# A change to a kernel

A Trainium2 kernel in raw Bass. Each change is traced through the code before it is run; then its result is given, and at the end why.

## The inputs

From the reference program:

~~~python
kernel_name = 'mk_adaln_d2_jaxref_r8_7bc368'
~~~

The reference program's inputs, by name, type and shape:

~~~text
L0_attn_hidden_states: float32 [1, 2048, 128]
L0_attn_q_w: float32 [1024, 128]
L0_attn_k_w: float32 [256, 128]
L0_attn_v_w: float32 [256, 128]
L0_attn_o_w: float32 [128, 1024]
L0_attn_dw_r: float32 [128, 1, 7]
L0_attn_pw_r: float32 [128, 128]
L0_attn_dw_i: float32 [128, 1, 7]
L0_attn_pw_i: float32 [128, 128]
L0_attn_gate_w: float32 [128, 128]
L0_attn_alpha_raw: float32 [1]
L0_ffn_w1_w: float32 [512, 128]
L0_ffn_w1_s: float32 [512]
L0_ffn_w2_w: float32 [512, 128]
L0_ffn_w2_s: float32 [512]
L0_ffn_h1_w: float32 [512, 512]
L0_ffn_h1_s: float32 [512]
L0_ffn_h2_w: float32 [512, 512]
L0_ffn_h2_s: float32 [512]
L0_ffn_w3_w: float32 [128, 512]
L0_ffn_w3_s: float32 [128]
L0_c: float32 [1, 128]
L0_wmod: float32 [128, 768]
L1_attn_qkv_w: float32 [384, 128]
L1_attn_qkv_b: float32 [384]
L1_attn_fc_w: float32 [128, 128]
L1_attn_fc_b: float32 [128]
L1_ffn_rw1: float32 [128, 512]
L1_ffn_rb1: float32 [512]
L1_ffn_rw2: float32 [512, 8]
L1_ffn_rb2: float32 [8]
L1_ffn_W1: float32 [8, 128, 512]
L1_ffn_b1: float32 [8, 512]
L1_ffn_W2: float32 [8, 512, 128]
L1_ffn_b2: float32 [8, 128]
L1_c: float32 [1, 128]
L1_wmod: float32 [128, 768]
~~~

## The kernel

This version passes the check below. Parts that the changes do not touch are left out, as marked.

~~~python
from collections import namedtuple
from contextlib import ExitStack
import numpy as np
import concourse.bass as bass
from concourse import mybir
F32 = mybir.dt.float32
F32R = mybir.dt.float32r
BF16 = mybir.dt.bfloat16
I32 = mybir.dt.int32
ALU = mybir.AluOpType
ACT = mybir.ActivationFunctionType
AX = mybir.AxisListType.X
# ... lines 13 to 22 left out
HEADS, KV, HD = 16, 4, 64
FF = 512
FB = FF // P
# ... lines 26 to 32 left out
CONSTS = [("ident", 128), ("before", 64), ("ones", 128), ("lo_q", 1), ("lo_k", 1), ("one_rows", 1)]
MODS = [("c", 2), ("wmod0", 768), ("wmod1", 768), ("dft", 4 * M), ("idft", 128), ("mask_row", 128),
        ("mask_col", 512)]
SPECTRAL = [("qw", 1024), ("kw", 256), ("vw", 256), ("ow", 1024), ("dw_r", KS), ("dw_i", KS), ("pw_r", 128),
            ("pw_i", 128), ("gate_w", 128), ("alpha", 1)]
FFN = [("w1", 512), ("w2", 512), ("h1", 2048), ("h2", 2048), ("w3", 512), ("s1", 4), ("s2", 4), ("hs1", 4),
       ("hs2", 4), ("s3", 1)]
ATTN = [("kw1", 512), ("qw1", 512), ("vw1", H1 * VW), ("vb1", H1 * VW), ("kb1", HG), ("qb1", HG), ("fc", 128),
        ("fcb", 1)]
MOE = [("rw1", 512), ("rb1", 4), ("rw2", 32), ("rb2", 8), ("ew1", EXP * FF), ("eb1", EXP * FB),
       ("ew2", EXP * FF), ("eb2", 128)]
ROUTER = [("rw1", 512), ("rb1", 4), ("rw2", 32), ("rb2", 8), ("eb2", 128), ("eb1", EXP * FB)]
# ... lines 45 to 54 left out
x2_ready kq_ready kq_hi kq_full kq_done v_ones vbias_step vbias_ready v_ready v_copied q_filled busy_done bank_ready bank_read rows_read m_top m_step
first_filled mrow_in st_ready exp_done pv_ready u_copied u_zero u_rcp z_scaled oT_ready oT_copied fc_ready
gains_made x_biased aux_ready zero_set buf_zero index_made index_real moe_consts row_made row_twin rh_ready rh_copied
sc_ready sc_part rw2_ready sc_read pick_step picked gate_exp gate_step prod_made place_ready placed slot_ready sent count_ready tab_step b1_step y_scaled
# ... lines 59 to 61 left out
def adaln_pair(nc, x_in, consts_in, mods_in, spectral_in, ffn_in, attn_in, moe_in, out):
    with ExitStack() as ctx:
        def sb(name, shape, dt=F32, where=ctx, side=None):
            return where.enter_context(nc.sbuf_tensor(name, shape, dt, side=side))
        sem = namedtuple("Semaphores", SEMS)(*[ctx.enter_context(nc.semaphore(n)) for n in SEMS])
        ps = ctx.enter_context(nc.psum_tensor("ps", [P, 8, 512], F32))
# ... lines 68 to 71 left out
        CW = sb("CW", [P, width(CONSTS)])
# ... lines 73 to 105 left out
        index = sb("index", [P, 257], I32)
# ... lines 107 to 111 left out
        with l0:
            FW = sb("FW", [P, width(FFN)], where=l0)
            spectral = ExitStack()
            with spectral:
                DW = sb("DW", [P, width(MODS)], where=spectral)
                SW = sb("SW", [P, width(SPECTRAL)], where=spectral)
# ... lines 118 to 154 left out
        rh = sb("rh", [P, 2, FB, 512], side="right")
# ... lines 156 to 162 left out
        partT = sb("partT", [P, 512], side="right")
# ... lines 164 to 224 left out
        cw, dw_, sw, fw, aw, mw = (columns(t, p) for t, p in ((CW, CONSTS), (DW, MODS), (SW, SPECTRAL), (FW, FFN),
# ... lines 226 to 229 left out
        def bank(n):
            return ps[:, n, :]
# ... lines 232 to 243 left out
        for s in range(256):
# ... lines 245 to 248 left out
            if s % 16 == turn_kt and s > 16:
                turns.append(("turn", s // 16))
            if s % 16 == rows_kt and s < 240:
                turns.append(("rows", s // 16 + 1))
        turns.append(("turn", 16))
        turn_at = {t: i for i, t in enumerate(turns)}
        last_nat = max(turn_at[t] for t in turns if t[0] == "nat")
        last_k = 4 * (256 - LEAD + 1)
        def score(n):
            return bank((4, 5, 7)[n % 3] if n < last_k else (3, 4, 5, 7)[n % 4])
        w_in = (sem.w_in0, sem.w_in1, sem.w_in2, sem.w_in3, sem.w_in4)
        read_in = (sem.read_in0, sem.read_in1, sem.read_in2, sem.read_in3, sem.read_in4)
        added = (sem.added0, sem.added1)
        tiles_read = [(TILES + 4 - n) // 5 for n in range(5)]
        row_at, choice_at, tile_at, base_at, lower_at, limit_at = 0, 32, 34, 57, 65, 193
        w1_at = width(MOE[:4])
        b1_at, w2_at, b2_at = width(MOE[:5]), width(MOE[:6]), width(MOE[:7])
        experts = moe_in[:, w1_at:w1_at + 2 * (w2_at - w1_at)].rearrange("p (k c) -> p k c", k=2)
        def turned_bank(k, b):
            return ((1, 2, 6, 7), (1, 2, 3, 0))[k - 1][b]
        def up_bank(fb):
            return bank((0, 1, 4, 5)[fb])
        def turn_bank(*what):
            if what == ("turn", 16):
                return 4
            at = turn_at[what]
            return 2 * (at % 2) if at <= last_nat else at % 2
# ... lines 276 to 293 stand in the diff
        def wait_turn(engine, *what):
            at = turn_at[what]
            behind = at - 2 if at <= last_nat else at - 1
            if behind >= 0:
                engine.wait_ge(sem.bank_read, reads[behind])
                if turns[behind][0] == "rows":
                    engine.wait_ge(sem.rows_read, turns[behind][1] + 1)
        stacks = [(0, 0, tb) for tb in range(TB - 1)] + [(1, 0, 0), (0, 0, TB - 1)] + [(0, 1, tb) for tb in range(TB)] \
            + [(1, hg, 0) for hg in range(1, HG)] + [(0, hg, tb) for hg in range(2, HG) for tb in range(TB)] \
            + [(1, hg, tb) for hg in range(HG) for tb in range(1, TB)]
        early = 5
        items = [("stack", n) for n in range(20)] + [("value", u) for u in range(NT // 2)] \
            + [("stack", n) for n in range(20, len(stacks))]
        item_at = {item: i for i, item in enumerate(items)}
        def between(part_):
            total = len(items) - early
            return items[early + total * part_ // (2 * LEAD):early + total * (part_ + 1) // (2 * LEAD)]
        def item_bank(*what):
            return 4 + item_at[what] % 4
        def wait_item_bank(engine, *what):
            if item_at[what] >= 4:
                kind, n = items[item_at[what] - 4]
                if kind == "value":
                    engine.wait_ge(sem.v_copied, n + 1)
                elif n < early:
                    engine.wait_ge(sem.kq_done, n + 1)
# ... lines 320 to 323 left out
        def norm_no(k, t):
            return 1 + [m == k and a <= t < b for m, a, b in norms].index(True)
        def table_no(k, t):
            return 1 + [m == k and a <= t < b for m, a, b in by_table].index(True)
# ... lines 328 to 390 left out
        def _(pool):
# ... lines 392 to 394 left out
            pool.iota(index[:, row_at:row_at + 2 * NT], [[TOK, 2], [1, NT]], base=-2 * TOK, channel_multiplier=NT) \
                .then_inc(sem.index_made, 1)
            pool.iota(index[:, choice_at:choice_at + 2], [[1, 2]], base=0, channel_multiplier=0).then_inc(sem.index_made, 1)
            pool.iota(index[:, tile_at:tile_at + TILES], [[1, TILES]], base=0, channel_multiplier=0).then_inc(sem.index_made, 1)
            pool.iota(index[:, limit_at:limit_at + 64], [[TOK, EXP], [SLOTS, 8]], base=0, channel_multiplier=0).then_inc(sem.index_made, 1)
            pool.iota(index[:, base_at:base_at + EXP], [[TOK, EXP]], base=0, channel_multiplier=0).then_inc(sem.index_made, 1)
            pool.iota(index[:, lower_at:lower_at + P], [[1, P]], base=0, channel_multiplier=-1).then_inc(sem.index_made, 1)
            pool.wait_ge(sem.index_made, 6)
            pool.tensor_copy(index_f[:, :], index[:, :]).then_inc(sem.index_real, 1)
# ... lines 404 to 466 left out
            pool.tensor_tensor(fcg[:, :], aw["fc"], gb[:, 2, :], ALU.mult).then_inc(sem.gains_made, 1)
# ... lines 468 to 475 left out
            for grp in range(1, 16):
# ... lines 477 to 479 left out
                if grp == 13:
                    pool.wait_ge(sem.moe_in, 48)
                    pool.tensor_copy(rw1_[0][:, :], mw["rw1"]).then_inc(sem.weight_split, 1)
                    pool.memset(rw2p[:, :, :], 0.0).then_inc(sem.rw2_ready, 1)
                    pool.wait_ge(sem.weight_split, 6)
                    pool.tensor_tensor(rw1_[1][:, :], mw["rw1"], rw1_[0][:, :].bitcast(F32), ALU.subtract).then_inc(sem.weight_split, 1)
                    pool.wait_ge(sem.rw2_ready, 1)
                    pool.tensor_copy(rw2p[:, :, 0:EXP], mw["rw2"].rearrange("p (f e) -> p f e", e=EXP)).then_inc(sem.rw2_ready, 1)
# ... lines 488 to 507 left out
        def _(act):
# ... lines 509 to 519 left out
            def ln_out(k, b):
                act.wait_ge(sem.zT_ready, TB * (k - 1) + b + 1)
                at = turned_bank(k, b)
                act.activation(hT[:, 512 * b:512 * b + 512], bank(at), ACT.Identity,
                               bias=modv[:, 3 * k:3 * k + 1], scale=cv[:, k:k + 1]).then_inc(sem.hT_ready, 1)
                if k != 2:
                    first = (hT0 if k == 1 else hT1)[0]
                    act.activation(first[:, 512 * b:512 * b + 512], bank(at), ACT.Identity,
                                   bias=modv[:, 3 * k:3 * k + 1], scale=cv[:, k:k + 1]) \
# ... lines 529 to 539 left out
            for n in range(4):
                act.wait_ge(sem.qkv_ready, n + 1)
                act.activation(QT[:, 2 * n:2 * n + 2, :], bank(4 + n).rearrange("p (b n) -> p b n", b=2),
                               ACT.Copy).then_inc(sem.q_copied, 1)
            act.wait_ge(sem.qkv_ready, 5)
            act.wait_ge(sem.zero_set, 2)
            for half in range(2):
                rows = slice(64 * half, 64 * half + 64)
                act.activation(Kp[rows, :, half::2, :],
                               ps[rows, 0, :].rearrange("p (j r n) -> p r j n", j=2, r=2), ACT.Copy) \
                   .then_inc(sem.kv_copied, 1)
            act.wait_ge(sem.qkv_ready, 6)
            act.activation(Vl[:, :, :], bank(1).rearrange("p (r n) -> p r n", r=2), ACT.Copy) \
# ... lines 553 to 555 left out
            def low_exp(i):
# ... lines 557 to 559 left out
                for b in range(G4):
                    act.activation(Pn[:, i % 4, b, :], ps[:, low_bank[i % 4], b * P:b * P + P], ACT.Exp,
                                   bias=sneg[:, i % 4, b:b + 1], scale=float(HD) ** -0.5,
# ... lines 563 to 565 left out
            for i, (ri, j) in enumerate(groups):
                act.wait_ge(sem.pT_ready, i + 1)
                act.activation(PT[:, i % 2, :], bank(2 + i % 2), ACT.Copy).then_inc(sem.pT_copied, 1)
# ... lines 569 to 572 left out
                act.activation(OT[rows, 4 * (j // 2):4 * (j // 2) + 4, ri, :],
                               ps[rows, 2 + i % 2, :].rearrange("p (b n) -> p b n", b=4), ACT.Copy) \
# ... lines 575 to 578 left out
            for b in range(4):
                act.wait_ge(sem.yT_ready, b + 1)
                act.activation(YT[:, 4 * b:4 * b + 4, :], tiles4(bank(1 + b)), ACT.Copy).then_inc(sem.yT_copied, 1)
# ... lines 582 to 586 left out
            def ffn_gates(tb, then=None):
                def first_part(fb):
                    act.wait_ge(sem.af_ready, 4 * tb + fb + 1)
                    act.activation(act_a[0][:, fb, :], af[:, fb % 2, :], ACT.Copy).then_inc(sem.ah_ready, 1)
# ... lines 591 to 599 left out
            def gains():
                act.wait_ge(sem.bcast_ready, 5)
                act.activation(gb[:, 0:4, :], ps[:, 7, :].rearrange("p (n d) -> p n d", n=4), ACT.Copy).then_inc(sem.bcast_copied, 1)
                act.activation(gb[:, 4, :], ps[:, 6, 0:P], ACT.Copy).then_inc(sem.bcast_copied, 1)
            def split_h2():
                act.activation(h2_[0][:, :], fw["h2"], ACT.Copy).then_inc(sem.weight_split, 1)
# ... lines 606 to 639 left out
            def stack(n):
# ... lines 641 to 644 left out
                act.activation(hi[:, n % 4, :], bank(item_bank("stack", n)), ACT.Identity, bias=(kb_lo, qb_lo)[kq][:, hg:hg + 1],
                               scale=cw[("lo_k", "lo_q")[kq]]).then_inc(sem.kq_hi, 1)
                if n >= early:
                    act.activation(full[:, n % 4, :], bank(item_bank("stack", n)), ACT.Identity,
                                   bias=(kb_one, aw["qb1"])[kq][:, hg:hg + 1]).then_inc(sem.kq_full, 1)
            def value_tiles(u):
# ... lines 651 to 653 left out
                act.activation(V[:, 2 * u:2 * u + 2, :].rearrange("p t (h w) -> p t h w", w=VW)[:, :, :, 0:D1],
                               bank(item_bank("value", u)).rearrange("p (t h w) -> p t h w", t=2, w=VW)[:, :, :, 0:D1],
                               ACT.Copy).then_inc(sem.v_copied, 1)
            def copy_max_rows(grp):
# ... lines 658 to 660 left out
                act.activation(mT[:, :], ps[0:8, turn_bank("rows", grp), :], ACT.Copy).then_inc(sem.rows_read, 1)
            def exps(s):
                if s % 16 == (rows_kt + 1) % 16 and 0 < s < 240:
                    copy_max_rows(s // 16 + 1)
                for g in range(G4):
                    if s % 16 == 2 and g == 0 and s > 16:
                        act.wait_ge(sem.pv_ready, 16 * (s // 16))
                        act.activation(U[:, :], bank(6), ACT.Copy).then_inc(sem.u_copied, 1)
                    n = 4 * s + g
                    if g == 0:
                        if due(s - 3):
                            act.wait_ge(sem.pv_ready, s - 3)
                    act.wait_ge(sem.st_ready, n + 1)
                    act.activation(probs[:, 4 * ((s + 2) % 4) + g, :], score(n), ACT.Exp, scale=SCALE1) \
                       .then_inc(sem.exp_done, 1)
            for n in range(4):
                stack(n)
            ln_out(2, 3)
            for n in range(4, early):
                stack(n)
            act.activation(idle_s[:, 3:4], cw["ones"][:, 0:1], ACT.Exp).then_inc(sem.tables, 1)
            for part_ in range(2 * LEAD):
                for kind, n in between(part_):
                    (stack if kind == "stack" else value_tiles)(n)
                if part_ == 37:
                    copy_max_rows(0)
            for s in range(256):
                if s == 2:
                    act.wait_ge(sem.kq_done, len(stacks))
                exps(s)
# ... lines 691 to 712 stand in the diff
                    act.wait_ge(sem.gl_ready, i - 1)
                act.activation(gh[:, i % 2, :], ps[:, 6 + i % 2, 0:SLOTS], ACT.Identity, bias=modv[:, 9:10], scale=cv[:, 3:4]) \
                   .then_inc(sem.gh_ready, 1)
                if i > 1:
                    act.wait_ge(sem.eh_ready, 4 * (i - 1))
                act.activation(ghh[:, i % 2, :], ps[:, 6 + i % 2, 0:SLOTS], ACT.Identity, bias=modv[:, 9:10], scale=cv[:, 3:4]) \
                   .then_inc(sem.hh_ready, 1)
            def hidden(i):
                if i == 0:
                    act.wait_ge(sem.b1_step, 3)
                if i > 1:
                    act.wait_ge(sem.ey_ready, i - 1)
                for fb in range(FB):
                    act.wait_ge(sem.eh_ready, 4 * i + fb + 1)
                    act.activation(eh[:, i % 2, fb, :], up_bank(fb)[:, 0:SLOTS], ACT.Relu, bias=b1[:, i, fb:fb + 1]) \
                       .then_inc(sem.eh_copied, 1)
            modulate(0)
            modulate(1)
            hidden(0)
            for i in range(TILES):
                if i + 1 < TILES:
                    hidden(i + 1)
                if i + 2 < TILES:
                    modulate(i + 2)
                if i == 3:
                    act.wait_ge(sem.gate_step, 2)
                    act.activation(gate[:, :, :], sc[:, :, :], ACT.Exp).then_inc(sem.gate_exp, 1)
            for tb in range(TB):
# ... lines 741 to 743 left out
                act.activation(gtT[:, tb % 2, :], ps[0:8, 6 + tb % 2, :], ACT.Copy).then_inc(sem.gtT_copied, 1)
# ... lines 745 to 750 left out
        def _(pe):
# ... lines 752 to 824 left out
            pe.matmul(ps[:, 3, 0:1], aw["fc"], vcol[:, :], start=True, stop=True).then_inc(sem.vbias_ready, 1)
# ... lines 826 to 953 left out
            def turn_outputs(grp):
                pe.wait_ge(sem.u_copied, grp)
                wait_turn(pe, "turn", grp)
                for qt in range(4):
                    last = pe.transpose(ps[:, turn_bank("turn", grp), qt * P:qt * P + P], U[:, qt * P:qt * P + P], ident)
# ... lines 959 to 980 left out
                    last = pe.matmul(bank(4 + i % 2), Ks[:, 0, 0:P], Ks[:, 0, 0:512], start=True, stop=True)
                return last
            def keep_warm():
                pe.matmul(bank(2), Ks[64:96, 0, 0:P], Ks[64:96, 0, 0:512], start=True, stop=True)
            def heads(b):
                if 0 < b < 3:
                    pe.wait_ge(sem.oT_copied, b)
                elif b == 3:
                    pe.wait_ge(sem.bank_read, reads[-1])
                for i in range(4):
                    last = pe.transpose(ps[:, head_bank(b), i * P:i * P + P], z[:, 4 * b + i, :], ident)
                last.then_inc(sem.oT_ready, 1)
            def fc(b):
                pe.wait_ge(sem.oT_copied, b + 1)
                pe.wait_ge(sem.gains_made, 1)
                if b == 1:
                    pe.wait_ge(sem.rows_read, 16)
                if 0 < b < 3:
                    pe.wait_ge(sem.aux_ready, b)
                for i in range(4):
                    last = pe.matmul(ps[:, fc_bank(b), i * P:i * P + P], OnT[:, b % 2, i * P:i * P + P], fcg[:, :],
                                     start=True, stop=True)
                last.then_inc(sem.fc_ready, 1)
            def turn_z(b):
                pe.wait_ge(sem.ln_z, rows_made(3, 4 * b + 3))
                if b == 0:
# ... lines 1007 to 1026 stand in the diff
                pe.wait_ge(sem.rh_copied, 5 * tb + 4)
                pe.wait_ge(sem.rw2_ready, 2)
                for fb in range(FB):
                    last = pe.matmul(ps[32 * fb:32 * fb + 32, part_bank(tb), :], rw2p[:, fb, :], rh[:, tb % 2, fb, :],
                                     start=True, stop=True, skip_group_check=True)
                last.then_inc(sem.sc_part, 1)
            def router_scores(tb):
                pe.wait_ge(sem.rh_copied, 5 * tb + 5)
                pe.wait_ge(sem.moe_consts, 3)
                if tb:
                    pe.wait_ge(sem.prod_made, tb)
                else:
                    pe.wait_ge(sem.aux_ready, 3)
                for qt in range(4):
                    last = pe.matmul(ps[:, last_turn, qt * EXP:qt * EXP + EXP], partT[:, qt * P:qt * P + P], sel[:, :],
                                     start=True, stop=True)
                last.then_inc(sem.sc_ready, 1)
            def places(tb):
                pe.wait_ge(sem.sc_read, tb + 1)
                pe.wait_ge(sem.picked, 4 * tb + 1)
                to = ps[:, last_turn, 0:4 * EXP].rearrange("p (q e) -> p q e", e=EXP)
                pe.matmul(to, lower[:, :], picks[:, 4 * tb:4 * tb + 4, :], start=True, stop=False, skip_group_check=True)
                pe.wait_ge(sem.picked, 4 * tb + 4)
                pe.matmul(to, cw["ones"], upto[:, 4 * tb:4 * tb + 4, :], start=False, stop=True,
# ... lines 1051 to 1057 stand in the diff
                if stage == "heads":
                    heads(b)
                elif stage == "fc":
                    fc(b)
                elif stage == "turn_z":
                    turn_z(b)
                elif stage == "router":
                    router(b, tail[n][2])
                elif stage == "scores_turned":
                    scores_turned(b)
                elif stage == "scores":
                    router_scores(b)
                else:
                    places(b)
            def step(s):
                hg, kt = s // 16 % 4, s % 16
                if kt == 0:
                    pe.wait_ge(sem.mrow_in, 32 * (s // 16 + 1))
                def scores(g):
                    n = 4 * s + g
                    if n == last_k:
                        pe.wait_ge(sem.bank_read, reads[last_nat])
                    if n >= last_k + 3:
                        pe.wait_ge(sem.exp_done, n - 3)
                    elif due(n - 2):
                        pe.wait_ge(sem.exp_done, n - 2)
                    rows = slice(32 * g, 32 * g + 32)
                    pe.matmul(score(n), Ks[rows, hg, kt * P:kt * P + P], Qb[rows, hg, :],
                              start=True, stop=True).then_inc(sem.st_ready, 1)
                scores(0)
                if 0 < s <= 256 - LEAD:
                    nat(s - 1 + LEAD, 1)
                scores(1)
# ... lines 1091 to 1098 left out
                scores(2)
                if s < 256 - LEAD:
                    nat(s + LEAD, 0)
                scores(3)
# ... lines 1103 to 1106 left out
                elif s == 1:
# ... lines 1108 to 1115 left out
                    max_rows(s // 16 + 1)
            for n in range(early):
                if n == 2:
                    pe.wait_ge(sem.w3_scaled, TB)
                if n == 4:
                    unread(0, 1)
                    z_transposes(2, 3)
                pe.wait_ge(sem.hT_ready, TB + 1 + stacks[n][2])
                stack(n)
            pe.wait_ge(sem.hT_ready, TB * 2)
            unread(0, 3)
            pe.wait_ge(sem.kq_done, early)
            for k in range(LEAD):
                for half in range(2):
                    nat(k, half)
                    for kind, n in between(2 * k + half):
                        (stack if kind == "stack" else value_tiles)(n)
                if k == 18:
                    max_rows(0)
            pe.wait_ge(sem.kq_full, len(stacks) - 3 - early)
            unread(item_bank("stack", len(stacks) - 4), 3)
            pe.wait_ge(sem.kq_full, len(stacks) - early)
            pe.wait_ge(sem.v_copied, NT // 2)
            keep_busy(2)
            for s in range(256):
                step(s)
# ... lines 1142 to 1164 stand in the diff
            pe.wait_ge(sem.picked, NT)
            pe.matmul(ps[:, 2, 0:EXP], cw["ones"], upto[:, NT, :], start=True, stop=True).then_inc(sem.count_ready, 1)
            def turn_gates(tb):
                pe.wait_ge(sem.gate_step, 5)
                if tb > 1:
                    pe.wait_ge(sem.gtT_copied, tb - 1)
                else:
                    pe.wait_ge(sem.hh_ready, TILES)
                    pe.wait_ge(sem.gh_ready, TILES)
                for qt in range(4):
                    last = pe.transpose(ps[0:8, 6 + tb % 2, qt * P:qt * P + P], gate[:, 4 * tb + qt, :], ident)
                last.then_inc(sem.gtT_ready, 1)
            def bias_sums(tb):
                pe.wait_ge(sem.gtT_copied, tb + 1)
                pe.wait_ge(sem.moe_consts, 2)
                pe.wait_ge(sem.eh_copied, 4 * TILES)
                if tb > 1:
                    pe.wait_ge(sem.base_ready, tb - 1)
                for qt in range(4):
                    last = pe.matmul(ps[:, 4 + tb % 2, qt * P:qt * P + P], gtT[:, tb % 2, qt * P:qt * P + P], eb2g[:, :],
                                     start=True, stop=True)
                last.then_inc(sem.b2_ready, 1)
            pe.wait_ge(sem.tab_step, 1)
            unread(3, 4)
            pe.wait_ge(sem.w1_lo, 1)
            unread(3, 5)
# ... lines 1191 to 1218 left out
            pe.wait_ge(sem.rh_copied, 5 * TB)
# ... lines 1220 to 1237 left out
        def _(dve):
# ... lines 1239 to 1255 left out
            def normal(k, first, last):
                for t in range(first, last):
                    to = z[:, t, :] if k < 3 else zx[:, t, 0, 0:P]
                    dve.tensor_scalar(to, x[:, t, :], mv[:, t, 0:1], rstd[:, t:t + 1],
                                      ALU.subtract, ALU.mult).then_inc(sem.ln_z, 1)
            def ln(k):
                variance(k)
                inverse(k)
                normal(k, 0, NT)
# ... lines 1265 to 1414 left out
            normal(1, 0, 4)
# ... lines 1416 to 1460 left out
            normal(1, 4, 8)
            ffn_b(0, (lambda: normal(1, 8, 12), lambda: normal(1, 12, 16), lambda: second_parts(1)))
# ... lines 1463 to 1477 left out
            normal(2, 0, 12)
# ... lines 1479 to 1483 left out
            normal(2, 12, NT)
            def maxima(k, pair):
                at = turn_bank("nat", k, pair)
                dve.wait_ge(sem.bank_ready, turn_at["nat", k, pair] + 1)
                dve.tensor_reduce(mx[:, k // 16 % 2, k % 16 // 4, k % 4, 2 * pair:2 * pair + 2], ps[:, at:at + 2, :],
                                  AX, ALU.max).then_inc(sem.bank_read, 1)
            def maximum(grp):
                dve.wait_ge(sem.bank_read, turn_read("nat", 16 * grp + 15, 1))
# ... lines 1492 to 1496 left out
            def normalise(grp):
                dve.wait_ge(sem.bank_read, turn_read("turn", grp) - 1)
                dve.wait_ge(sem.bank_ready, turn_at["turn", grp] + 1)
                turned = bank(turn_bank("turn", grp)).rearrange("p (q g w) -> p q g w", q=4, g=G4)
# ... lines 1501 to 1504 left out
                dve.tensor_tensor(to, turned[:, :, :, 0:D1], wide(rden[:, :, :], [P, 4, G4, D1], 3), ALU.mult) \
                   .then_inc(sem.bank_read, 1)
# ... lines 1507 to 1538 left out
            dve.tensor_tensor(eb2g[:, :], mw["eb2"][0:EXP, :], gb[0:EXP, 1, :], ALU.mult).then_inc(sem.moe_consts, 1)
# ... lines 1540 to 1546 left out
            def residual(b):
                dve.wait_ge(sem.fc_ready, b + 1)
                dve.wait_ge(sem.x_biased, b + 1)
                xt = x[:, 4 * b:4 * b + 4, :]
                dve.tensor_tensor(xt, tiles4(bank(fc_bank(b))), xt, ALU.add).then_inc(sem.aux_ready, 1)
            def block_stats(b):
                dve.wait_ge(sem.aux_ready, b + 1)
                ln_stats(3, b)
# ... lines 1555 to 1557 left out
                dve.tensor_scalar(root[:, 0, 0:w_], mv[:, first:last, 1], 1e-5, None, ALU.add).then_inc(sem.root_step, 1)
                dve.tensor_scalar(root[:, 1, 0:w_], mv[:, first:last, 1], 1e-5, -0.5, ALU.add, ALU.mult).then_inc(sem.root_step, 1)
                dve.wait_ge(sem.root_step, at + 2)
                dve.tensor_scalar(y.bitcast(I32), root[:, 0, 0:w_].bitcast(I32), -0.5, 1597463007.0, ALU.mult, ALU.add) \
                   .then_inc(sem.root_step, 1)
                for n in range(3):
                    dve.wait_ge(sem.root_step, at + 3 + 3 * n)
                    dve.tensor_tensor(root[:, 2, 0:w_], y, y, ALU.mult).then_inc(sem.root_step, 1)
                    dve.wait_ge(sem.root_step, at + 4 + 3 * n)
                    dve.tensor_tensor(root[:, 2, 0:w_], root[:, 2, 0:w_], root[:, 1, 0:w_], ALU.mult).then_inc(sem.root_step, 1)
                    dve.wait_ge(sem.root_step, at + 5 + 3 * n)
                    dve.scalar_tensor_tensor(out=y, in0=root[:, 2, 0:w_], scalar=1.5, in1=y, op0=ALU.add, op1=ALU.mult) \
                       .then_inc(sem.root_step if n < 2 else sem.ln_z, 1)
                dve.wait_ge(sem.ln_z, rows_made(3, first) - 1)
            def twin(b):
                dve.wait_ge(sem.ln_z, rows_made(3, 4 * b + 3))
                dve.tensor_copy(zx[:, 4 * b:4 * b + 4, 1, 0:P], zx[:, 4 * b:4 * b + 4, 0, 0:P]).then_inc(sem.row_twin, 1)
            def modulated(b):
                dve.wait_ge(sem.zT_ready, TB * 2 + b + 1)
                dve.tensor_scalar(hT[:, 512 * b:512 * b + 512], bank(first_turn), cv[:, 3:4], modv[:, 9:10], ALU.mult, ALU.add) \
                   .then_inc(sem.hT_ready, 1)
            def both_parts(b):
                block = slice(512 * b, 512 * b + 512)
                dve.wait_ge(sem.hT_ready, TB * 2 + b + 1)
                dve.tensor_copy(hT1[0][:, block], hT[:, block]).then_inc(sem.hT_first, 1)
                dve.wait_ge(sem.hT_first, TB + b + 1)
# ... lines 1584 to 1589 stand in the diff
            def parts_copied(tb):
                if tb:
                    dve.wait_ge(sem.sc_ready, tb)
                dve.wait_ge(sem.sc_part, tb + 1)
                dve.tensor_copy(partT[:, :], bank(part_bank(tb))).then_inc(sem.rh_copied, 1)
            def biased(tb):
                mine = cols(tb, 4)
                dve.wait_ge(sem.sc_ready, tb + 1)
                dve.tensor_tensor(sc[:, mine, :], ps[:, last_turn, 0:4 * EXP].rearrange("p (q e) -> p q e", e=EXP),
                                  wide(mw["rb2"], [P, 4, EXP], 1), ALU.add).then_inc(sem.sc_read, 1)
            def compared(tb):
                at, ranks, mine = 7 * tb, [P, 4, EXP, EXP], cols(tb, 4)
                dve.wait_ge(sem.sc_read, tb + 1)
                other, own = wide(sc[:, mine, :], ranks, 2), wide(sc[:, mine, :], ranks, 3)
                dve.tensor_tensor(cmp[:, :, :, :], other, own, ALU.is_gt).then_inc(sem.pick_step, 1)
                dve.tensor_tensor(tie[:, :, :, :], other, own, ALU.is_equal).then_inc(sem.pick_step, 1)
                dve.wait_ge(sem.pick_step, at + 2)
                earlier = wide(cw["before"].rearrange("p (e j) -> p e j", e=EXP), ranks, 1)
                dve.tensor_tensor(tie[:, :, :, :], tie[:, :, :, :], earlier, ALU.mult).then_inc(sem.pick_step, 1)
                dve.wait_ge(sem.pick_step, at + 3)
                dve.tensor_tensor(cmp[:, :, :, :], cmp[:, :, :, :], tie[:, :, :, :], ALU.add).then_inc(sem.pick_step, 1)
            def ranked(tb):
                at, mine = 7 * tb, cols(tb, 4)
                dve.wait_ge(sem.pick_step, at + 4)
                dve.tensor_reduce(rank[:, :, :], cmp[:, :, :, :], AX, ALU.add).then_inc(sem.pick_step, 1)
                dve.wait_ge(sem.pick_step, at + 5)
                dve.tensor_scalar(picks[:, mine, :], rank[:, :, :], 2.0, None, ALU.is_lt).then_inc(sem.pick_step, 1)
                for q in range(4):
                    if q:
                        dve.wait_ge(sem.picked, 4 * tb + q)
                    else:
                        dve.wait_ge(sem.pick_step, at + 6)
                        dve.wait_ge(sem.picked, 4 * tb)
                    dve.tensor_tensor(upto[:, 4 * tb + q + 1, :], upto[:, 4 * tb + q, :], picks[:, 4 * tb + q, :], ALU.add) \
                       .then_inc(sem.picked, 1)
                dve.tensor_tensor(chosen[:, mine, :, :], wide(rank[:, :, :], [P, 4, 2, EXP], 2),
                                  index_f[:, choice_at:choice_at + 2].unsqueeze(1).unsqueeze(3).broadcast_to([P, 4, 2, EXP]),
                                  ALU.is_equal).then_inc(sem.pick_step, 1)
            def slots(tb):
                mine = cols(tb, 4)
                dve.wait_ge(sem.pick_step, 7 * (tb + 1))
                dve.wait_ge(sem.place_ready, tb + 1)
                to = ps[:, last_turn, 0:4 * EXP].rearrange("p (q e) -> p q e", e=EXP)
                dve.tensor_tensor(prod[:, :, :, :], chosen[:, mine, :, :], wide(to, [P, 4, 2, EXP], 2), ALU.mult).then_inc(sem.prod_made, 1)
                dve.wait_ge(sem.prod_made, tb + 1)
                dve.tensor_reduce(slot_f[:, :, :], prod[:, :, :, :], AX, ALU.add).then_inc(sem.placed, 1)
                dve.wait_ge(sem.placed, tb + 1)
                dve.tensor_copy(slot[:, mine, :], slot_f[:, :, :]).then_inc(sem.slot_ready, 1)
            turned(0)
            residual(0)
            block_stats(0)
# ... lines 1641 to 1656 stand in the diff
            relu(0, 3)
            parts_copied(0)
            modulated(1)
            both_parts(1)
            biased(0)
            normal(3, 8, 12)
            relu(1, 0)
            relu(1, 1)
# ... lines 1665 to 1695 stand in the diff
            ranked(3)
            slots(3)
            dve.wait_ge(sem.count_ready, 1)
            dve.tensor_tensor(over[:, :, :], wide(ps[:, 2, 0:EXP], [P, EXP, 8], 2),
                              index_f[:, limit_at:limit_at + 64].rearrange("p (e j) -> p e j", j=8), ALU.is_gt).then_inc(sem.tab_step, 1)
            dve.wait_ge(sem.tab_step, 1)
            dve.tensor_reduce(tiles_of[:, :], over[:, :, :], AX, ALU.add).then_inc(sem.tab_step, 1)
            dve.wait_ge(sem.tab_step, 2)
            dve.tensor_tensor(tri[:, :, :], wide(tiles_of[:, :], [P, EXP, EXP], 1),
                              cw["before"].rearrange("p (e j) -> p e j", e=EXP), ALU.mult).then_inc(sem.tab_step, 1)
            dve.wait_ge(sem.tab_step, 3)
            dve.tensor_reduce(starts[:, :], tri[:, :, :], AX, ALU.add).then_inc(sem.tab_step, 1)
            dve.wait_ge(sem.tab_step, 4)
            dve.tensor_tensor(ends[:, :], starts[:, :], tiles_of[:, :], ALU.add).then_inc(sem.tab_step, 1)
            dve.wait_ge(sem.tab_step, 5)
            numbers = index_f[:, tile_at:tile_at + TILES]
            dve.tensor_tensor(past[:, :, :], wide(ends[:, :], [P, TILES, EXP], 1), wide(numbers, [P, TILES, EXP], 2),
                              ALU.is_le).then_inc(sem.tab_step, 1)
            dve.wait_ge(sem.tab_step, 6)
            dve.tensor_reduce(expert_f[:, :], past[:, :, :], AX, ALU.add).then_inc(sem.tab_step, 1)
            dve.tensor_tensor(past_tiles[:, :, :], past[:, :, :], wide(tiles_of[:, :], [P, TILES, EXP], 1), ALU.mult) \
               .then_inc(sem.tab_step, 1)
            dve.wait_ge(sem.tab_step, 8)
            dve.tensor_reduce(first_f[:, :], past_tiles[:, :, :], AX, ALU.add).then_inc(sem.tab_step, 1)
            dve.wait_ge(sem.tab_step, 9)
            dve.tensor_tensor(first_f[:, :], numbers, first_f[:, :], ALU.subtract).then_inc(sem.tab_step, 1)
# ... lines 1722 to 1742 left out
            def b1_table():
# ... lines 1744 to 1747 left out
                dve.tensor_tensor(b1_parts[:, :, :, :], wide(own_expert[:, :, :], [P, TILES, FB, EXP], 2),
                                  wide(mw["eb1"].rearrange("p (e f) -> p f e", f=FB), [P, TILES, FB, EXP], 1), ALU.mult).then_inc(sem.b1_step, 1)
                dve.wait_ge(sem.b1_step, 2)
                dve.tensor_reduce(b1[:, :, :], b1_parts[:, :, :, :], AX, ALU.add).then_inc(sem.b1_step, 1)
            def gates(part_):
# ... lines 1753 to 1756 left out
                elif part_ == 1:
# ... lines 1758 to 1761 left out
                elif part_ == 2:
# ... lines 1763 to 1766 left out
                elif part_ == 3:
# ... lines 1768 to 1778 left out
            for i in range(TILES):
# ... lines 1780 to 1788 left out
                if i in (2, 5, 6, 7, 8):
                    gates((2, 5, 6, 7, 8).index(i))
# ... lines 1791 to 1827 left out
        "before": np.tile(np.tril(np.ones((EXP, EXP)), -1).reshape(1, -1), (P, 1)),
# ... lines 1829 to 1840 left out
def kernel(**inputs):
# ... lines 1842 to 1868 left out
    attn = {
# ... lines 1870 to 1872 left out
        "qb1": _stack(qkv_b[:, 0]).T, "fc": i["L1_attn_fc_w"].T, "fcb": _columns(i["L1_attn_fc_b"]),
    }
    moe = {
        "rw1": i["L1_ffn_rw1"], "rb1": _columns(i["L1_ffn_rb1"]), "rw2": _blocks(i["L1_ffn_rw2"]),
# ... lines 1877 to 1892 left out
~~~

## The check

Each version is built for the chip and then run in the instruction-level simulator with its race detector on. The run must end, and the outputs must be finite and agree with the reference within bounds. A version can fail by a data race, a semaphore race, a deadlock, NaN or inf, wrong values, a read of memory that it has not written, or a refusal by the build. The simulator fills memory that was never written with NaN and refuses most reads of bytes that still belong to an earlier tile. The race detector takes semaphore waits and drains, with what follows from them, as order. Queue order serves between TensorE's matmuls and transposes, except in the row-tile case below; on another engine it does not order a compute instruction's write after an earlier compute instruction's read, whatever the distance. It also counts as data races, when nothing orders them, two engines on one PSUM bank and 32-partition quadrant, reads included; two matmuls from different row tiles of one tiling mode into one bank and quadrant; and two Pool instructions in which different Q7 cores both read or both write the same 16 partitions, the cores being counted from each operand's start partition. A wait on an engine's compute instruction covers its earlier compute instructions. Most reads of SBUF or PSUM bytes last written under another tensor's name are refused, padding included.

## Change 1, to the kernel above

~~~diff
--- before.py
+++ after.py
@@ -276,18 +276,21 @@
         first_turn = turn_bank("turn", 15)
         last_turn = 1 - first_turn
         def rh_bank(tb, fb):
-            return (6, 4, 5, 7)[fb] if tb == 3 else (2, first_turn)[fb % 2]
+            if tb == 3:
+                return (6, 4, 5, 7)[fb]
+            return (2, first_turn)[tb and fb % 2]
         def part_bank(tb):
             return 6 if tb == 3 else 2
         def head_bank(b):
             return 5 if b == 3 else first_turn
         def fc_bank(b):
             return (2, last_turn, last_turn, 7)[b]
-        tail = (("heads", 0), None, ("fc", 0), ("heads", 1), None, ("fc", 1), ("heads", 2), None, ("fc", 2), None,
-                ("turn_z", 0), None, None, None, ("router", 0, 0), ("router", 0, 1), None, ("router", 0, 2), None,
-                ("router", 0, 3), None, ("scores_turned", 0), ("turn_z", 1), None, ("scores", 0), None,
-                ("router", 1, 0), ("router", 1, 1), None, ("router", 1, 2), None, ("places", 0), ("router", 1, 3),
-                None, ("scores_turned", 1), ("turn_z", 2), None, None, ("scores", 1), None)
+        tail = (("heads", 0), ("fc", 0), ("heads", 1), None, ("fc", 1), ("heads", 2), None, ("turn_z", 0), ("fc", 2),
+                None, ("router", 0, 0), None, ("router", 0, 1), None, ("router", 0, 2), None, ("router", 0, 3),
+                ("turn_z", 1), ("scores_turned", 0), None, ("scores", 0), ("router", 1, 0), ("router", 1, 1), None,
+                ("router", 1, 2), ("places", 0), ("router", 1, 3), None, ("scores_turned", 1), ("turn_z", 2), None,
+                ("scores", 1), None, ("router", 2, 0), ("router", 2, 1), ("places", 1), ("router", 2, 2),
+                ("router", 2, 3), None, ("scores_turned", 2))
         reads = [sum(t[0] != "rows" for t in turns[:i + 1]) for i in range(len(turns))]
         def turn_read(*what):
             return reads[turn_at[what]]
@@ -691,22 +694,17 @@
             act.wait_ge(sem.pv_ready, 256)
             act.activation(U[:, :], bank(6), ACT.Copy).then_inc(sem.u_copied, 1)
             act.activation(idle_s[:, 0:1], cw["ones"][:, 0:1], ACT.Sqrt).then_inc(sem.tables, 1)
-            def relu(tb, fb):
-                act.wait_ge(sem.rh_ready, 4 * tb + fb + 1)
-                act.activation(rh[:, tb % 2, fb, :], bank(rh_bank(tb, fb)), ACT.Relu, bias=mw["rb1"][:, fb:fb + 1]) \
-                   .then_inc(sem.rh_copied, 1)
-            act.wait_ge(sem.sc_part, 1)
-            for fb in range(FB):
-                relu(2, fb)
             ln_std(3, 12)
-            act.wait_ge(sem.sc_part, 3)
-            act.wait_ge(sem.sc_ready, 2)
-            act.activation(partT[:, :], bank(part_bank(2)), ACT.Copy).then_inc(sem.rh_copied, 1)
             act.wait_ge(sem.zT_ready, TB * 3)
             act.activation(hT[:, 512 * 3:512 * 4], bank(first_turn), ACT.Identity, bias=modv[:, 9:10], scale=cv[:, 3:4]) \
                .then_inc(sem.hT_ready, 1)
+            act.wait_ge(sem.sc_part, 2)
             for fb in range(FB):
-                relu(3, fb)
+                act.wait_ge(sem.rh_ready, 13 + fb)
+                if fb == 0:
+                    act.wait_ge(sem.rh_copied, 15)
+                act.activation(rh[:, 1, fb, :], bank(rh_bank(3, fb)), ACT.Relu, bias=mw["rb1"][:, fb:fb + 1]) \
+                   .then_inc(sem.rh_copied, 1)
             def modulate(i):
                 act.wait_ge(sem.gT_ready, i + 1)
                 if i > 1:
@@ -1007,20 +1005,20 @@
                     pe.wait_ge(sem.oT_copied, 3)
                 elif b == 1:
                     pe.wait_ge(sem.bank_read, turn_read("turn", 15))
-                if 0 < b:
-                    pe.wait_ge(sem.rh_copied, 5 * b - 1)
+                elif b == 2:
+                    pe.wait_ge(sem.rh_copied, 9)
                 for i in range(4):
                     last = pe.transpose(ps[:, first_turn, i * P:i * P + P], zx[:, 4 * b + i, 0, 0:P], ident)
                 last.then_inc(sem.zT_ready, 1)
             def router(tb, fb):
                 pe.wait_ge(sem.weight_split, 7)
                 pe.wait_ge(sem.hT_second, TB + tb + 1)
-                if tb < 3 and fb > 1:
+                if tb == 0 and fb:
+                    pe.wait_ge(sem.rh_copied, fb)
+                elif tb < 3 and fb > 1:
                     pe.wait_ge(sem.rh_copied, 5 * tb + fb - 1)
                 elif tb and fb == 0:
                     pe.wait_ge(sem.rh_copied, 5 * tb)
-                elif tb == 0 and fb == 1:
-                    pe.wait_ge(sem.bank_read, turn_read("turn", 15))
                 three(bank(rh_bank(tb, fb)), both(rw1_, every, slice(fb * P, fb * P + P)), both(hT1, every, cols(tb, 512)),
                       True, True).then_inc(sem.rh_ready, 1)
             def scores_turned(tb):
@@ -1051,7 +1049,7 @@
                           skip_group_check=True).then_inc(sem.place_ready, 1)
             def ahead(n):
                 if tail[n] is None:
-                    if n == 1 or 5 < n < 14:
+                    if 5 < n < tail.index(("router", 0, 0)):
                         keep_warm()
                     return
                 stage, b = tail[n][0:2]
@@ -1142,23 +1140,15 @@
             for s in (254, 255):
                 for half in range(2):
                     values(s, half)
-            router(2, 0)
+            router_scores(2)
             turn_outputs(16)
-            places(1)
             heads(3)
-            router(2, 1)
             fc(3)
-            router(2, 2)
-            router(2, 3)
-            scores_turned(2)
             pe.wait_ge(sem.rh_copied, 14)
             turn_z(3)
-            router_scores(2)
-            router(3, 0)
-            router(3, 1)
             places(2)
-            router(3, 2)
-            router(3, 3)
+            for fb in range(FB):
+                router(3, fb)
             scores_turned(3)
             router_scores(3)
             places(3)
@@ -1584,6 +1574,8 @@
                 dve.tensor_tensor(hT1[1][:, block], hT[:, block], hT1[0][:, block].bitcast(F32), ALU.subtract) \
                    .then_inc(sem.hT_second, 1)
             def relu(tb, fb):
+                if tb > 1 and fb == 0:
+                    dve.wait_ge(sem.sc_part, tb - 1)
                 dve.wait_ge(sem.rh_ready, 4 * tb + fb + 1)
                 dve.tensor_scalar(rh[:, tb % 2, fb, :], bank(rh_bank(tb, fb)), mw["rb1"][:, fb:fb + 1], 0.0, ALU.add, ALU.max) \
                    .then_inc(sem.rh_copied, 1)
@@ -1641,16 +1633,16 @@
             turned(1)
             root_inverse(0, 4, 0)
             residual(1)
+            normal(3, 0, 4)
             turned(2)
-            normal(3, 0, 4)
-            residual(2)
-            block_stats(1)
             modulated(0)
             both_parts(0)
+            residual(2)
+            relu(0, 0)
+            block_stats(1)
+            relu(0, 1)
             block_stats(2)
             normalise(15)
-            relu(0, 0)
-            relu(0, 1)
             root_inverse(4, 12, 11)
             relu(0, 2)
             normal(3, 4, 8)
@@ -1665,31 +1657,36 @@
             compared(0)
             ranked(0)
             relu(1, 2)
+            slots(0)
             twin(0)
             relu(1, 3)
-            slots(0)
-            twin(1)
             parts_copied(1)
             modulated(2)
             both_parts(2)
-            twin(2)
             biased(1)
             compared(1)
             ranked(1)
+            relu(2, 0)
+            relu(2, 1)
+            slots(1)
+            twin(1)
+            relu(2, 2)
+            relu(2, 3)
+            twin(2)
+            parts_copied(2)
             normalise(16)
-            slots(1)
+            biased(2)
             turned(3)
+            compared(2)
             residual(3)
             block_stats(3)
             variance(3, 12)
             inverse(3, 12)
             normal(3, 12, 16)
-            biased(2)
-            compared(2)
+            ranked(2)
             both_parts(3)
-            ranked(2)
+            slots(2)
             twin(3)
-            slots(2)
             parts_copied(3)
             biased(3)
             compared(3)
~~~

### Trace

1. Diff inventory.
 - `rh_bank`: for tb 0 every fb goes to bank 2; tb 1 and 2 keep `(2, first_turn)`; tb 3 is unchanged.
 - `tail`: new PE order, with block 2's router inside the loop.
 - ACT: block 2 ReLUs and its `partT` copy are removed. Block 3 ReLUs stay, with waits on `sc_part` 2 and `rh_copied` 15.
 - `turn_z` and `router`: changed waits on `rh_copied` and `bank_read`.
 - `ahead`: keep_warm range changes.
 - PE epilogue: reordered.
 - DVE `relu`: gains a `sc_part` wait for tb > 1.
 - DVE sequence: reordered.

2. Length of `tail`. The old tuple has 40 entries. The new one has 9 through ("fc", 2), 17 through ("router", 0, 3), 24 through the None after ("router", 1, 1), 31 through the None after ("turn_z", 2), and 40 at ("scores_turned", 2). The hidden call sites of `ahead` therefore still cover it. `tail.index(("router", 0, 0))` is 10.

3. Opening: heads(0), fc(0), heads(1), None, fc(1), heads(2), None, turn_z(0), fc(2). Each heads b > 0 waits `oT_copied` b, so `first_turn` has been read. fc(1) waits `aux_ready` 1 and `rows_read` 16; fc(2) waits `aux_ready` 2, so residual(1) has read `last_turn`. DVE runs turned(0), residual(0), block_stats(0), turned(1), root_inverse, residual(1), normal(3,0,4), turned(2), modulated(0), both_parts(0), residual(2). turn_z(0) needs `oT_copied` 3 and the first four rows, both produced before modulated(0). residual(2) needs fc(2), which PE issues without needing modulated(0). No cycle.

4. keep_warm writes bank 2 at n = 6 and 9. Could it meet residual(0) reading fc(0) there? fc(1) at n = 4 waited `aux_ready` 1, so that read is over. The old n = 1 call would now follow fc(0) directly, but n = 1 is fc(0) itself and the range starts at 6. router(0,0) at n = 10 follows on the same queue.

5. Turn 15 uses `first_turn`; its call site is left out. In the passing code turn_z(0) at n = 10 does not wait for normalise(15), while router(0,1) at n = 15 does, so turn_outputs(15) lies after n = 10 and before n = 15. The new turn_z(0) is at 7. Does modulated(0) finish reading before turn 15 overwrites it? router(0,0) at n = 10 waits `hT_second` TB+1, incremented by both_parts(0) after modulated(0). So that closes for any place after n = 10. turn_z(1) at n = 17 waits `bank_read` for turn 15, which is issued by then.

6. Could DVE and PE stall around normalise(15)? DVE order is relu(0,0), block_stats(1), relu(0,1), block_stats(2), normalise(15). router(0,1) at 12 waits `rh_copied` 1 and router(0,2) at 14 waits 2; both come before normalise(15). Only router(0,3) at 16 waits 3, from relu(0,2) after normalise(15), and turn 15 is issued before n = 15. No cycle.

7. Block 0 in one bank: router(0,fb) waits `rh_copied` fb, so relu(0,fb-1) has read bank 2. scores_turned(0) at 18 waits 4, then writes bank 2. `parts_copied(0)` makes 5. turn_z(1) no longer waits `rh_copied`; no block 0 ReLU reads `first_turn` now, since `(2, first_turn)[tb and fb % 2]` gives index 0. Its rows come from normal(3,4,8), which precedes relu(0,3). Closed.

8. Block 1: router(1,0) waits 5, so bank 2 is read. router(1,1) writes `first_turn`, last read by modulated(1), which `hT_second` TB+2 covers. fb 2 waits 6 and fb 3 waits 7, the relu values for fb 0 and 1. places(0) at 25 needs `picked` 4 from ranked(0), and ranked(0) precedes relu(1,2) on DVE, whose router is at 24. slots(0) needs places(0) at 25, relu(1,3) needs router at 26, parts_copied(1) needs 28. The orders agree. turn_z(2) waits 9, so relu(1,3) has read `first_turn`.

9. Block 2: scores(1) at 31 needs `rh_copied` 10 and `prod_made` 1; both are done before biased(1). router(2,0) waits 10. router(2,1) follows modulated(2) through `hT_second` TB+3. places(1) at 35 needs ranked(1), which is before relu(2,0). DVE then takes relu(2,0), relu(2,1), slots(1), twin(1), relu(2,2), relu(2,3). Routers (2,2) and (2,3) wait 11 and 12, from the first two ReLUs. scores_turned(2) waits 14; parts_copied(2) makes 15. `rh[:, 0]` is overwritten by relu(2,0) after `sc_part` 1, so PE's block 0 read is over.

10. Epilogue: router_scores(2) needs 15 and `prod_made` 2. turn_outputs(16) writes bank 4 after `u_copied` 16, which ACT does after its last exp. heads(3) waits for normalise(16), now just after parts_copied(2). biased(2) before turned(3) needs router_scores(2), already issued. fc(3) waits `oT_copied` 4. turn_z(3) waits 14, so relu(2,3) has read `first_turn`. It needs normal(3,12,16) on DVE, behind residual(3) (fc(3)) and ACT's `ln_std(3, 12)`, which no longer stands behind ReLUs. places(2) needs ranked(2), after that normal. both_parts(3) needs ACT's hT write, which follows turn_z(3). Then slots(2) gets places(2). No cycle.

11. Block 3 banks 6, 4, 5, 7. Bank 6 was read into U (`u_copied` 16), 4 by normalise(16) (heads(3) waited), 5 by turned(3) (fc(3) waited), 7 by residual(3), which precedes both_parts(3) and so `hT_second` TB+4. ACT overwrites `rh[:, 1]` after `sc_part` 2. scores_turned(3) waits 19 before reusing bank 6.

12. Is `rh_copied` racy with two incrementing engines? DVE makes 1 to 15; ACT's first block 3 increment follows its wait for 15 and makes 16 to 19; parts_copied(3) waits `sc_part` 4, itself after 19, and makes 20. The same holds for `hT_ready`: ACT's twelfth follows `zT_ready` 12, which PE gives after `rh_copied` 14, long after modulated(2). No threshold can be met by other increments.

13. DVE write-after-read. `partT` is rewritten after `sc_ready` tb. `cmp`, `tie` and `rank` are rewritten by compared(t+1) and ranked(t+1) after slots(t), which waits `pick_step` 7(t+1); slots(0), slots(1) and slots(2) still precede compared(1), compared(2) and compared(3). For `upto`, `ranked` waits `picked`. `ln_z` increments keep their order (root_inverse, normal 0–4, root_inverse, 4–8, 8–12, inverse, 12–16), so `rows_made` still holds.

14. slots(0) now precedes twin(0), slots(1) precedes twin(1), and slots(2) precedes twin(3). Does the Pool sender take `slot_ready` as proof of the twin rows? Its lines are left out. `twin` increments its own `row_twin` in the order 0 to 3, but no printed line shows who waits on it, so this stays a residual risk.

15. New operands: DVE `relu` on block 2 is the same instruction as on blocks 0 and 1, with one PSUM input and an SBUF pointer scalar. The Trainium skill's PSUM page allows VectorE such a read and counts only tensor inputs against its one-PSUM-input limit. The changed bank accesses traced above are ordered by semaphores, which that page's rule by bank and quadrant asks for.

16. Weighing. The riskiest new access is turn_z(0) at n = 7 and turn_z(1) without its `rh_copied` wait, both on `first_turn`; `hT_second` TB+1 at router(0,0) and the single-bank `rh_bank(0, fb)` close them. No cycle and no unordered reuse was found. The hidden Pool sender and hidden `ahead` sites leave modest doubt. The forecast is a pass.

Verdict before the run: it passes the check (chance of passing: 80 in 100).

### Result

The version passed the check. It also gave the right result on a Trainium2 chip.

## Why change 1 passed

A near version failed with a data race:

~~~text
PsumBankConflict: PSUM bank conflict (core 0): DVE READ(ps) and the earlier PE WRITE(ps) both use PSUM bank 2, partitions 0-31, and nothing orders them: the earlier instruction is PE instruction #4868 and engine DVE is only synchronized with PE instructions through #4861.
Prior Instruction I-12261 :  PE Matmult out=[dt.float32@ps_set+1024:[[4096, 128], [1, 512]]] in=[dt.float32r@Ks_set+524288:[[8192, 32], [1, 512]], dt.float32r@Ks_set+524288:[[8192, 32], [1, 128]]] start_tensor_calc=True stop_tensor_calc=True tile_size=(32, 128) tile_position=(64, 0) 
[cut]
~~~

From that version to this one:

~~~diff
--- before.py
+++ after.py
@@ -1050,5 +1050,5 @@
             def ahead(n):
                 if tail[n] is None:
-                    if n == 1 or 5 < n < 14:
+                    if 5 < n < tail.index(("router", 0, 0)):
                         keep_warm()
                     return
~~~

The easiest place to break it is bank 2. `keep_warm` writes `bank(2)` with no semaphore, and the new `rh_bank` puts every block 0 router product there. The new `tail` has `("router", 0, 0)` at index 10 and `None` at 3, 6, 9, 11, 13, 15 and later.

The passing line `if 5 < n < tail.index(("router", 0, 0)):` warms only at 6 and 9. By then `fc(1)` at 4 has waited `aux_ready` 1, given by `residual(0)` after it read `fc(0)` out of bank 2.

The near version's `5 < n < 14` also warms at 11 and 13. Its `n == 1` is idle, because entry 1 is `fc(0)`. Its message names the PE write: 32 rows of `Ks` at `tile_position=(64, 0)`, which is `Ks[64:96, 0, ...]` in `keep_warm`. The DVE read is likely `relu(0, 0)`, whose wait on `rh_ready` covers `router(0, 0)`, likely #4861, but not the later #4868. The message does not say which of the two calls it was; 11 is likely.

In the kernel before the change `("router", 0, 0)` stood at index 14, so the literal 14 was exactly its place.

The deciding rule is in the message, and the Trainium skill's PSUM page states it too: two engines on one bank and quadrant need an order.

The trace in hindsight. The forecast was right. Step 4 decided it: warming only at 6 and 9, `fc(0)` read by then, `router(0,0)` at 10. Its clause "The old n = 1 call would now follow fc(0) directly" is set right by the rest of its own sentence: entry 1 is `fc(0)`, so the old condition makes no call there; its real danger was 11 and 13, which the step never names. Step 16 calls `turn_z` the riskiest access, while the near run broke on `keep_warm`.

Step 5 rested on the left-out place of `turn_outputs(15)`, and step 14 on the left-out users of `row_twin`. The pass settles both for the simulator, and the chip gave the right result. The other recounted indices and thresholds hold, among them 40 entries and `rh_copied` 9, 14, 15 and 19.

To carry over. When a schedule list is reordered, recompute every literal index range that selects its idle slots, and check that no filler matmul into a shared PSUM bank can run after a real product there until another engine's read of that product is known to be over.
